# A change to a kernel

A Trainium2 kernel in Tile for eight cores. Each change is traced through the code before it is run; then its result is given, and at the end why.

## The inputs

From the reference program:

~~~python
kernel_name = 'mk_xattn_seq_d2_seqx_r4_8c29da'
~~~

The reference program's inputs, by name, type and shape, before any split over the cores:

~~~text
x: bfloat16 [2, 512, 320]
ctx_768: bfloat16 [2, 1024, 192]
L0_xattn_w_q: bfloat16 [320, 320]
L0_xattn_w_k: bfloat16 [192, 320]
L0_xattn_w_v: bfloat16 [192, 320]
L0_xattn_w_k_dis: bfloat16 [192, 320]
L0_xattn_w_v_dis: bfloat16 [192, 320]
L0_xattn_w_out: bfloat16 [320, 320]
L0_xattn_b_out: bfloat16 [320]
L1_xattn_Wq: bfloat16 [320, 320]
L1_xattn_Wk: bfloat16 [192, 320]
L1_xattn_Wv: bfloat16 [192, 320]
L1_xattn_Wo: bfloat16 [320, 320]
L1_xattn_bo: bfloat16 [320]
~~~

## The kernel

This version passes the check below.

~~~python
import contextlib
import concourse.bass as bass
from concourse import mybir
from concourse.kernels.custom_comms.operand import get_peer_info
from concourse.libnrt import PhysicalAddress, logical_to_physical_core_id
BF = mybir.dt.bfloat16
F32 = mybir.dt.float32
ALU = mybir.AluOpType
ACT = mybir.ActivationFunctionType
ET = mybir.EngineType
PS = bass.MemoryType.PSUM
EC = [(0, 112), (112, 112), (224, 96)]
SHIFT = 32.0
def input_shard_spec():
    return {
        "x": ("core_a", ("core_b", "hbm"), None),
        "ctx_768": ("core_a", None, None),
    }
def kernel(tc, ins, outs):
    nc = tc.nc
    out = outs[0]
    x, ctx = ins["x"], ins["ctx_768"]
    ctx0 = ctx[0, :, :]
    with (
        tc.tile_pool(name="const", bufs=1) as cp,
        tc.tile_pool(name="work", bufs=1) as wp,
        tc.tile_pool(name="pt", bufs=14) as ptp,
        tc.manual_schedule(),
        contextlib.ExitStack() as stack,
        contextlib.ExitStack() as kv_done,
    ):
        x_sb = cp.tile([128, 320], BF, name="x_sb")
        tok = cp.tile([128, 192], BF, name="tok")
        wq0 = cp.tile([112, 3, 320], BF, name="wq0")
        wkd = cp.tile([96, 2, 320], BF, name="wkd")
        wk0 = cp.tile([96, 2, 320], BF, name="wk0")
        wvd = cp.tile([96, 2, 320], BF, name="wvd")
        wv0 = cp.tile([96, 2, 320], BF, name="wv0")
        wout = cp.tile([80, 4, 320], BF, name="wout")
        ctx_sb = cp.tile([128, 2, 192], BF, name="ctx_sb")
        wk1 = cp.tile([96, 2, 384], BF, name="wk1")
        wq1 = cp.tile([112, 3, 384], BF, name="wq1")
        wv1 = cp.tile([96, 2, 320], BF, name="wv1")
        wo = cp.tile([128, 3, 320], BF, name="wo")
        b0 = cp.tile([128, 320], BF, name="b0")
        sel0 = cp.tile([128, 128], BF, name="sel0")
        k_sl = [cp.tile([128, 3, 256], BF, name=f"k{d}") for d in range(4)]
        v_sl = [cp.tile([128, 2, 20, 17], BF, name=f"v{d}") for d in range(4)]
        every = cp.tile([128, 8, 320], BF, name="every")
        kbd = cp.tile([80, 4, 2, 48], BF, name="kbd")
        vbd = cp.tile([80, 4, 2, 48], BF, name="vbd")
        def rows(eng, t, w):
            eng.dma_start(out=t[:, 0:2, 0:320], in_=w[0:224, :].rearrange("(c p) e -> p c e", p=112))
            eng.dma_start(out=t[0:96, 2, 0:320], in_=w[224:320, :])
        def dcs(eng, t, w):
            eng.dma_start(out=t[:, :, 0:320], in_=w[:, :].rearrange("(c p) e -> p c e", p=96))
        zero = cp.tile([128, 512], BF, name="zero")
        ones = cp.tile([128, 128], BF, name="ones")
        ot = cp.tile([128, 3, 128], BF, name="ot")
        ident = cp.tile([128, 128], BF, name="ident")
        nc.vector.memset(zero[:], 0.0)
        nc.vector.memset(tok[64:128, :], 0.0)
        nc.vector.memset(tok[32:64, :], 0.0)
        nc.vector.memset(b0[:], 0.0)
        nc.scalar.preload_act_table_set("natural_log_exp_and_others")
        quarter = nc.scalar.partition_id() % 4
        nc.sync.dma_start(out=x_sb[:], in_=x[0, :, :])
        nc.gpsimd.dma_start(out=tok[0:32, :], in_=ctx0[0:32, :])
        nc.gpsimd.dma_start(out=tok[32:48, :], in_=ctx0[1008:1024, :])
        nc.gpsimd.memset(ident[:], 1.0)
        nc.gpsimd.affine_select(out=ident[:], in_=ident[:], compare_op=ALU.is_equal, fill=0.0, base=0,
                                pattern=[[-1, 128]], channel_multiplier=1)
        rows(nc.sync, wq0, ins["L0_xattn_w_q"])
        dcs(nc.sync, wkd, ins["L0_xattn_w_k_dis"])
        dcs(nc.sync, wk0, ins["L0_xattn_w_k"])
        dcs(nc.sync, wvd, ins["L0_xattn_w_v_dis"])
        dcs(nc.sync, wv0, ins["L0_xattn_w_v"])
        nc.sync.dma_start(out=wout[:], in_=ins["L0_xattn_w_out"][:, :].rearrange("(c p) e -> p c e", p=80))
        nc.scalar.dma_start(out=ctx_sb[:], in_=ctx0[bass.ds(quarter * 256, 256), :].rearrange("(p b) c -> p b c", b=2))
        nc.sync.dma_start(out=b0[0:1, :], in_=ins["L0_xattn_b_out"][:].unsqueeze(0))
        nc.sync.dma_start(out=b0[1:2, :], in_=ins["L1_xattn_bo"][:].unsqueeze(0))
        dcs(nc.sync, wk1, ins["L1_xattn_Wk"])
        dcs(nc.sync, wv1, ins["L1_xattn_Wv"])
        rows(nc.sync, wq1, ins["L1_xattn_Wq"])
        mpar = cp.tile([80, 2], F32, name="mpar")
        nc.gpsimd.memset(mpar[:], 1.0)
        nc.gpsimd.affine_select(out=mpar[:, 1:2], in_=mpar[:, 1:2], compare_op=ALU.is_ge, fill=0.0, base=-40,
                                pattern=[[0, 1]], channel_multiplier=1)
        nc.gpsimd.affine_select(out=mpar[:, 0:1], in_=mpar[:, 0:1], compare_op=ALU.is_ge, fill=0.0, base=39,
                                pattern=[[0, 1]], channel_multiplier=-1)
        b16 = cp.tile([96, 6], BF, name="b16")
        nc.gpsimd.memset(b16[:], 2.0)
        nc.gpsimd.memset(b16[:, 2:3], 1.0)
        nc.gpsimd.memset(b16[:, 5:6], 1.0)
        nc.gpsimd.affine_select(out=b16[:], in_=b16[:], compare_op=ALU.is_ge, fill=0.0, base=0,
                                pattern=[[-16, 6]], channel_multiplier=1)
        nc.gpsimd.affine_select(out=b16[:], in_=b16[:], compare_op=ALU.is_ge, fill=0.0, base=15,
                                pattern=[[16, 6]], channel_multiplier=-1)
        mq = cp.tile([128, 8], F32, name="mq")
        nc.gpsimd.memset(mq[:], 1.0)
        nc.gpsimd.affine_select(out=mq[:], in_=mq[:], compare_op=ALU.is_ge, fill=0.0, base=0,
                                pattern=[[-16, 8]], channel_multiplier=1)
        nc.gpsimd.affine_select(out=mq[:], in_=mq[:], compare_op=ALU.is_ge, fill=0.0, base=15,
                                pattern=[[16, 8]], channel_multiplier=-1)
        nc.vector.memset(vbd[:, 2:4, :, :], 0.0)
        nc.vector.memset(ot[64:128, 0, :], 0.0)
        nc.vector.memset(wo[64:128, 0, :], 0.0)
        nc.vector.memset(ones[:], 1.0)
        nc.vector.memset(sel0[:], 0.0)
        nc.vector.memset(sel0[0:1, :], 1.0)
        nc.vector.memset(wk1[:, :, 320:384], 0.0)
        nc.vector.memset(wq1[:, :, 320:384], 0.0)
        nc.vector.memset(v_sl[0][:, :, :, 16:17], 1.0)
        def open_exchange():
            nonlocal kv
            nc.gpsimd.memset(every[:].rearrange("p r e -> p (r e)").bitcast(F32), 0.0)
            kv = kv_done.enter_context(tc.collective(
                replica_groups=[list(range(8))], sems=7,
                shared_outs=[t[:] for d in (1, 2, 3) for t in (k_sl[d], v_sl[d])] + [every[:]]))
            w1o = ins["L1_xattn_Wo"]
            nc.gpsimd.dma_start(out=wo[0:64, 0, :], in_=w1o[0:64, :])
            nc.gpsimd.dma_start(out=wo[:, 1:3, :], in_=w1o[64:320, :].rearrange("(c p) e -> p c e", p=128))
        kv = None
        xt = wp.tile([112, 3, 128], BF, name="xt")
        tokT = wp.tile([96, 2, 3, 16], BF, name="tokT")
        qt = wp.tile([80, 4, 128], BF, name="qt")
        e0t = wp.tile([96, 4, 128], BF, name="e0t")
        r0 = wp.tile([128, 4, 6], BF, name="r0")
        r16 = wp.tile([128, 4, 6, 16], BF, name="r16")
        p0 = wp.tile([96, 4, 128], BF, name="p0")
        vw = wp.tile([96, 4, 320], BF, name="vw")
        ctxT = wp.tile([96, 2, 256], BF, name="ctxT")
        x1t = wp.tile([112, 3, 128], BF, name="x1t")
        qbd = wp.tile([128, 5, 4, 128], BF, name="qbd")
        def q1_mm(ps, m):
            for j, (e0, n) in enumerate(EC):
                nc.tensor.matmul(ps, lhsT=wq1[0:n, j, m * 128:(m + 1) * 128], rhs=x1t[0:n, j, :],
                                 start=j == 0, stop=j == 2)
        psX = stack.enter_context(tc.tile_pool(name="psX", bufs=2, space=PS))
        def mbank(shape, dt=F32):
            return psX.tile(shape, dt, name="m", tag="m")
        with tc.tile_pool(name="psF", bufs=6, space=PS) as psF:
            def bank(shape, dt=F32):
                return psF.tile(shape, dt, name="f", tag="f")
            junk = mbank([128, 512])
            def warm(n, cols=512):
                for _ in range(n):
                    nc.tensor.matmul(junk[:, 0:cols], lhsT=zero[:, 0:128], rhs=zero[:, 0:cols], start=True, stop=True)
            warm(4)
            for j, (e0, n) in enumerate(EC):
                xps = bank([112, 128], BF)
                nc.tensor.transpose(xps[0:n, :], x_sb[:, e0:e0 + n], ident[:])
                (nc.vector.tensor_copy if j == 1 else nc.scalar.copy)(xt[0:n, j, :], xps[0:n, :])
            open_exchange()
            warm(2, 128)
            qps = [bank([80, 2, 128]) for _ in range(2)]
            def q0_mm(j, ms):
                n = EC[j][1]
                for m in ms:
                    nc.tensor.matmul(qps[m // 2][:, m % 2, :], lhsT=wq0[0:n, j, m * 80:(m + 1) * 80], rhs=xt[0:n, j, :],
                                     start=j == 0 and m % 2 == 0, stop=j == 2 and m % 2 == 1, skip_group_check=True)
            q0_mm(0, range(4))
            q0_mm(1, range(4))
            tps = bank([96, 2, 128], BF)
            for c in range(2):
                nc.tensor.transpose(tps[:, c, :], tok[:, c * 96:(c + 1) * 96], ident[:])
            nc.vector.tensor_copy(tokT[:], tps[:, :, 0:48].rearrange("p c (s t) -> p c s t", t=16))
            q0_mm(2, range(4))
            nc.scalar.copy(qt[:, 0:2, :], qps[0][:])
            nc.vector.tensor_copy(qt[:, 2:4, :], qps[1][:])
            del qps
            def tok_proj(wdis, wan, ms):
                ps = bank([80, 2, 3, 16])
                for w, ts in ((wdis, slice(0, 3, 2)), (wan, slice(1, 2))):
                    for i, m in enumerate(ms):
                        for c in range(2):
                            nc.tensor.matmul(ps[:, i, ts, :], lhsT=w[:, c, m * 80:(m + 1) * 80],
                                             rhs=tokT[:, c, ts, :], start=c == 0, stop=c == 1)
                return ps
            def spread(eng, bd, hf, ps):
                ms = slice(2 * hf, 2 * hf + 2)
                ps = ps[:].rearrange("p m s t -> p m (s t)")
                if eng is nc.scalar:
                    nc.scalar.copy(bd[0:40, ms, 0, :], ps[0:40])
                    nc.scalar.mul(bd[:, ms, 1, :], ps, mpar[:, 1:2])
                else:
                    eng.tensor_tensor(bd[:, ms, :, :], ps.unsqueeze(2).broadcast_to([80, 2, 2, 48]),
                                      mpar[:].unsqueeze(1).unsqueeze(3).broadcast_to([80, 2, 2, 48]), op=ALU.mult)
            spread(nc.vector, kbd, 0, tok_proj(wkd, wk0, (0, 1)))
            spread(nc.vector, kbd, 1, tok_proj(wkd, wk0, (2, 3)))
            def s0_half(hf):
                s = bank([96, 2, 128])
                for i in range(2):
                    m = 2 * hf + i
                    nc.tensor.matmul(s[:, i, :], lhsT=kbd[:, m, :, :], rhs=qt[:, m, :], start=True, stop=True)
                nc.scalar.activation(e0t[:, 2 * hf:2 * hf + 2, :], s[:], ACT.Exp, scale=float(40 ** -0.5))
            s0_half(0)
            spread(nc.vector, vbd, 0, tok_proj(wvd, wv0, (0, 1)))
            s0_half(1)
            vps = tok_proj(wvd, wv0, (2, 3))
            cps = mbank([96, 2, 2, 128], BF)
            def k1_chunks(ms, bank=bank):
                ps = bank([128, len(ms), 256])
                for i, m in enumerate(ms):
                    for c in range(2):
                        nc.tensor.matmul(ps[:, i, :], lhsT=wk1[:, c, m * 128:(m + 1) * 128], rhs=ctxT[:, c, :],
                                         start=c == 0, stop=c == 1)
                return lambda: nc.scalar.copy(k_sl[0][:, ms[0]:ms[0] + len(ms), :], ps[:])
            def vw_block(m):
                ps = bank([96, 320])
                nc.tensor.matmul(ps[:], lhsT=vbd[:, m, :, :], rhs=wout[:, m, :], start=True, stop=True)
                nc.scalar.copy(vw[:, m, :], ps[:])
            def l_half(hf):
                l = bank([128, 2, 6])
                for i in range(2):
                    nc.tensor.matmul(l[:, i, :], lhsT=e0t[:, 2 * hf + i, :], rhs=b16[:], start=True, stop=True)
                with nc.allow_low_precision("bf16 softmax normaliser"):
                    nc.vector.reciprocal(r0[:, 2 * hf:2 * hf + 2, :], l[:])
                nc.vector.tensor_copy(r16[:, 2 * hf:2 * hf + 2, :, :],
                                      r0[:, 2 * hf:2 * hf + 2, :].unsqueeze(3).broadcast_to([128, 2, 6, 16]))
            x1ps = [bank([112, 2, 128]), bank([96, 1, 128])]
            def x1_mm(lhs, rhs, first=False, last=False):
                for j, (e0, n) in enumerate(EC):
                    nc.tensor.matmul(x1ps[j // 2][0:n, j % 2, :], lhsT=lhs(e0, n), rhs=rhs, start=first and j != 1,
                                     stop=last and j != 0, skip_group_check=True)
            def rb_half(hf):
                rb = bank([96, 2, 128])
                for i in range(2):
                    nc.tensor.matmul(rb[:, i, :], lhsT=r16[:, 2 * hf + i, :, :], rhs=ident[:], start=True, stop=True)
                nc.vector.tensor_tensor(p0[:, 2 * hf:2 * hf + 2, :], e0t[:, 2 * hf:2 * hf + 2, :], rb[:], op=ALU.mult)
            l_half(0)
            for c in range(2):
                for b in range(2):
                    nc.tensor.transpose(cps[:, c, b, :], ctx_sb[:, b, c * 96:(c + 1) * 96], ident[:])
            spread(nc.scalar, vbd, 1, vps)
            vw_block(0)
            l_half(1)
            vw_block(1)
            x1_mm(lambda e0, n: x_sb[:, e0:e0 + n], ident[:], first=True)
            x1_mm(lambda e0, n: b0[:, e0:e0 + n], sel0[:])
            rb_half(0)
            vw_block(2)
            vw_block(3)
            rb_half(1)
            nc.scalar.copy(ctxT[:], cps[:].rearrange("p c b k -> p c (b k)"))
            for m in range(4):
                x1_mm(lambda e0, n: vw[:, m, e0:e0 + n], p0[:, m, :], last=m == 3)
            nc.vector.tensor_copy(x1t[:, 0:2, :], x1ps[0][:])
            nc.scalar.copy(x1t[0:96, 2, :], x1ps[1][:, 0, :])
            k1_chunks((0,))()
            k1_chunks((1,))()
            q1 = [bank([128, 128]), bank([128, 128]), mbank([128, 3, 128])]
            q1_mm(q1[0][:], 0)
            q1_mm(q1[1][:], 0)
            nc.scalar.mul(qbd[:, 0, 3, :], q1[1][:], mq[:, 3:4])
            nc.vector.tensor_tensor(qbd[:, 0, 0:3, :], q1[0][:].unsqueeze(1).broadcast_to([128, 3, 128]),
                                    mq[:, 0:3].unsqueeze(2).broadcast_to([128, 3, 128]), op=ALU.mult)
            for m in range(3):
                q1_mm(q1[2][:, m, :], m)
            k1_chunks((2,), mbank)()
        def pa_of(arm, r):
            root = arm.logical - arm.logical % 8
            return PhysicalAddress.from_phys(
                logical_to_physical_core_id(root + r, arm.node_id_4, trn_type="TRN2"), node_id=arm.node_id_4)
        def send(cc, arm, r, dst, src, sem):
            peer = get_peer_info(arm.pa, pa_of(arm, r))
            cc.remote_dma(dst, src, remote_sem=sem, pid=peer.peer_pid, routing_id=peer.peer_routing_id,
                          dma_engine_mask=peer.peer_dma_mask)
        def arrivals(arm, src, dst):
            return bin(get_peer_info(pa_of(arm, src), pa_of(arm, dst)).peer_dma_mask).count("1")
        with tc.tile_pool(name="psS", bufs=2, space=PS, reuse_waits="tile") as psS:
            def spread_q(g):
                hh = g % 2 * 4
                nc.vector.tensor_tensor(qbd[:, g, :, :], q1[2][:, g // 2, :].unsqueeze(1).broadcast_to([128, 4, 128]),
                                        mq[:, hh:hh + 4].unsqueeze(2).broadcast_to([128, 4, 128]), op=ALU.mult)
            x1h = wp.tile([128, 320], BF, name="x1h")
            x1l = wp.tile([128, 320], BF, name="x1l")
            def v1_block(b):
                ps = mbank([128, 320])
                for c in range(2):
                    nc.tensor.matmul(ps[:], lhsT=ctxT[:, c, b * 128:(b + 1) * 128], rhs=wv1[:, c, :],
                                     start=c == 0, stop=c == 1)
                nc.vector.tensor_copy(v_sl[0][:, b, :, 0:16], ps[:].rearrange("p (h d) -> p h d", d=16))
            def exchange():
                inc = set()
                for arm in tc.SwitchCoreId([ET.Pool], n=128):
                    rank = arm.logical % 8
                    for i, sl in enumerate((k_sl, v_sl)):
                        for d in (1, 2, 3):
                            to = rank // 4 * 4 + (rank + d) % 4
                            send(kv, arm, to, sl[d][:], sl[0][:], kv.sems[3 * i + d - 1])
                            inc.add(arrivals(arm, rank, to))
                (inc,) = inc
                for i, sl in enumerate((k_sl, v_sl)):
                    for d in (1, 2, 3):
                        kv.wait_inc(kv.sems[3 * i + d - 1], inc, acquire=[sl[d][:]])
            res = None
            def residual(part):
                nonlocal res
                if part == 0:
                    res = mbank([128, 320])
                    nc.tensor.matmul(res[:], lhsT=ident[:], rhs=x_sb[:], start=True, stop=False)
                    nc.tensor.matmul(res[:], lhsT=ones[:], rhs=b0[:], start=False, stop=False)
                for m in (0,) if part == 0 else (1, 2, 3):
                    nc.tensor.matmul(res[:], lhsT=p0[:, m, :], rhs=vw[:, m, :], start=False, stop=m == 3)
                if part == 1:
                    nc.vector.tensor_copy(x1h[:], res[:])
                    nc.vector.tensor_tensor(x1l[:], res[:], x1h[:], op=ALU.subtract)
                    res = None
            side = [
                [lambda: spread_q(1), lambda: spread_q(2), ],
                [lambda: spread_q(3), lambda: v1_block(0), lambda: spread_q(4), lambda: v1_block(1), exchange],
                [lambda: residual(0)],
                [lambda: residual(1)],
            ]
            units = ([(g, d, b) for d in (0, 1) for g in range(5) for b in range(2)] +
                     [(g, d, b) for g in range(5) for d in (2, 3) for b in range(2)])
            o_bf = wp.tile([128, 20, 16], BF, name="o_bf")
            rl = wp.tile([128, 20], F32, name="rl")
            och = [(0, 64), (64, 128), (192, 128)]
            o = None
            post = []
            def flip(ch):
                c0, n = och[ch]
                t = mbank([128, 128], BF)
                nc.tensor.transpose(t[0:n, :], o_bf[:].rearrange("p h d -> p (h d)")[:, c0:c0 + n], ident[:])
                nc.vector.tensor_copy(ot[0:n, ch, :], t[0:n, :])
            def finish_group(g):
                hs = slice(4 * g, 4 * g + 4)
                nc.vector.reciprocal(rl[:, hs], o[:, hs, 16])
                nc.vector.tensor_tensor(o_bf[:, hs, :], o[:, hs, 0:16],
                                        rl[:, hs].unsqueeze(2).broadcast_to([128, 4, 16]), op=ALU.mult)
                if g in (0, 2):
                    post.append(g // 2)
            def pv(limit):
                nonlocal o
                for _ in range(min(limit, len(pend))):
                    if o is None:
                        o = mbank([128, 20, 17])
                    g, d, b, p = pend.pop(0)
                    for j in range(4):
                        nc.tensor.matmul(o[:, 4 * g + j, :], lhsT=p[:, j, :], rhs=v_sl[d][:, b, 4 * g + j, :],
                                         start=(g, d, b, j) == (0, 0, 0, 0), stop=(d, b, j) == (3, 1, 3),
                                         skip_group_check=True)
                    if (d, b) == (3, 1):
                        finish_group(g)
                        break
            sizes = [2] + [3] * 12 + [2]
            pend, late = [], []
            pos = 0
            for t, n in enumerate(sizes):
                us = units[pos:pos + n]
                pos += n
                s = psS.tile([128, 3, 4, 128], F32, name="s", tag="s")
                for i, (g, d, b) in enumerate(us):
                    nc.tensor.matmul(s[:, i, :, :], lhsT=k_sl[d][:, g // 2, b * 128:(b + 1) * 128],
                                     rhs=qbd[:, g, :, :], start=True, stop=True)
                p = ptp.tile([128, 3, 4, 128], BF, name="p")
                nc.scalar.activation(p[:, 0:n, :, :], s[:, 0:n, :, :], ACT.Exp, scale=0.25, bias=-SHIFT)
                while post:
                    flip(post.pop(0))
                for f in side[t] if t < len(side) else ():
                    f()
                pv(6)
                pend.extend(late)
                late = [(g, d, b, p[:, i, :, :]) for i, (g, d, b) in enumerate(us)]
            fin = [mbank([128, 160]), psS.tile([128, 3, 512], F32, name="fin", tag="s")]
            fin_out = [fin[0][:], fin[1][:, 0, 0:160]]
            def fin_mm(i, lhs, w, first=False, last=False):
                nc.tensor.matmul(fin_out[i], lhsT=lhs, rhs=w[:, 160 * i:160 * i + 160], start=first, stop=last)
            def fin_begin(i):
                fin_mm(i, ident[:], x1h, first=True)
                fin_mm(i, ident[:], x1l)
                for ch in range(2):
                    fin_mm(i, ot[:, ch, :], wo[:, ch, :])
            pv(6)
            fin_begin(0)
            pend.extend(late)
            pv(6)
            fin_begin(1)
            while pend:
                pv(6)
            nc.tensor.matmul(fin[1][:, 1, 0:128], lhsT=o_bf[:, 12:20, :], rhs=ident[:], start=True, stop=True)
            nc.vector.tensor_copy(ot[:, 2, :], fin[1][:, 1, 0:128])
            for i in range(2):
                fin_mm(i, ot[:, 2, :], wo[:, 2, :], last=True)
            mine = wp.tile([128, 320], BF, name="mine")
            nc.vector.tensor_copy(mine[:, 0:160], fin_out[0])
            nc.scalar.copy(mine[:, 160:320], fin_out[1])
        out_v = out.rearrange("b (r p) e -> p (b r) e", p=128)
        for arm in tc.SwitchCoreId([ET.Pool], n=128):
            rank = arm.logical % 8
            if rank == 0:
                kv.wait_inc(kv.sems[6], sum(arrivals(arm, r, 0) for r in range(1, 8)), acquire=[every[:]])
            else:
                send(kv, arm, 0, every[:, rank, :], mine[:], kv.sems[6])
        kv_done.close()
        nc.sync.dma_start(out=out_v[:, 0, :], in_=mine[:])
        nc.scalar.dma_start(out=out_v[:, 1:8, :], in_=every[:, 1:8, :])
~~~

## The check

Each version is built for the chip and then run in the instruction-level simulator with its race detector on. The run must end, and the outputs must be finite and agree with the reference within bounds. A version can fail by a data race, a semaphore race, a deadlock, NaN or inf, wrong values, a read of memory that it has not written, or a refusal by the build. The simulator fills memory that was never written with NaN and refuses most reads of bytes that still belong to an earlier tile. Tile gives a tile its slot at its first write; tiles of one tag take their slots in the order in which the code first writes them, while other ready work may be reordered; a deadlock over slots is found when the kernel is built. The race detector takes semaphore waits and drains, with what follows from them, as order. Queue order serves between TensorE's matmuls and transposes, except in the row-tile case below; on another engine it does not order a compute instruction's write after an earlier compute instruction's read, whatever the distance. It also counts as data races, when nothing orders them, two engines on one PSUM bank and 32-partition quadrant, reads included; two matmuls from different row tiles of one tiling mode into one bank and quadrant; and two Pool instructions in which different Q7 cores both read or both write the same 16 partitions, the cores being counted from each operand's start partition. A wait on an engine's compute instruction covers its earlier compute instructions. Most reads of SBUF or PSUM bytes last written under another tensor's name are refused, padding included.

## Change 1, to the kernel above

~~~diff
--- before.py
+++ after.py
@@ -205,7 +205,7 @@
                     for c in range(2):
                         nc.tensor.matmul(ps[:, i, :], lhsT=wk1[:, c, m * 128:(m + 1) * 128], rhs=ctxT[:, c, :],
                                          start=c == 0, stop=c == 1)
-                return lambda: nc.scalar.copy(k_sl[0][:, ms[0]:ms[0] + len(ms), :], ps[:])
+                return lambda: (nc.vector.tensor_copy if 2 in ms else nc.scalar.copy)(k_sl[0][:, ms[0]:ms[0] + len(ms), :], ps[:])
             def vw_block(m):
                 ps = bank([96, 320])
                 nc.tensor.matmul(ps[:], lhsT=vbd[:, m, :, :], rhs=wout[:, m, :], start=True, stop=True)
@@ -218,12 +218,10 @@
                     nc.vector.reciprocal(r0[:, 2 * hf:2 * hf + 2, :], l[:])
                 nc.vector.tensor_copy(r16[:, 2 * hf:2 * hf + 2, :, :],
                                       r0[:, 2 * hf:2 * hf + 2, :].unsqueeze(3).broadcast_to([128, 2, 6, 16]))
-            x1ps = [bank([112, 2, 128]), bank([96, 1, 128])]
             def x1_mm(lhs, rhs, first=False, last=False):
                 for j, (e0, n) in enumerate(EC):
-                    nc.tensor.matmul(x1ps[j // 2][0:n, j % 2, :], lhsT=lhs(e0, n), rhs=rhs, start=first and j != 1,
-                                     stop=last and j != 0, skip_group_check=True)
-            def rb_half(hf):
+                    nc.tensor.matmul(x1ps[j][0:n, :], lhsT=lhs(e0, n), rhs=rhs, start=first, stop=last)
+            def rb_half(hf, bank=bank):
                 rb = bank([96, 2, 128])
                 for i in range(2):
                     nc.tensor.matmul(rb[:, i, :], lhsT=r16[:, 2 * hf + i, :, :], rhs=ident[:], start=True, stop=True)
@@ -236,28 +234,32 @@
             vw_block(0)
             l_half(1)
             vw_block(1)
+            rb_half(0)
+            vw_block(2)
+            rb_half(1, mbank)
+            vw_block(3)
+            x1ps = [bank([112, 128]) for _ in range(3)]
             x1_mm(lambda e0, n: x_sb[:, e0:e0 + n], ident[:], first=True)
             x1_mm(lambda e0, n: b0[:, e0:e0 + n], sel0[:])
-            rb_half(0)
-            vw_block(2)
-            vw_block(3)
-            rb_half(1)
             nc.scalar.copy(ctxT[:], cps[:].rearrange("p c b k -> p c (b k)"))
             for m in range(4):
                 x1_mm(lambda e0, n: vw[:, m, e0:e0 + n], p0[:, m, :], last=m == 3)
-            nc.vector.tensor_copy(x1t[:, 0:2, :], x1ps[0][:])
-            nc.scalar.copy(x1t[0:96, 2, :], x1ps[1][:, 0, :])
+            for j, (e0, n) in enumerate(EC):
+                (nc.scalar.copy if j == 1 else nc.vector.tensor_copy)(x1t[0:n, j, :], x1ps[j][0:n, :])
             k1_chunks((0,))()
-            k1_chunks((1,))()
-            q1 = [bank([128, 128]), bank([128, 128]), mbank([128, 3, 128])]
+            q1 = [mbank([128, 128]), bank([128, 128]), mbank([128, 2, 128])]
             q1_mm(q1[0][:], 0)
             q1_mm(q1[1][:], 0)
             nc.scalar.mul(qbd[:, 0, 3, :], q1[1][:], mq[:, 3:4])
-            nc.vector.tensor_tensor(qbd[:, 0, 0:3, :], q1[0][:].unsqueeze(1).broadcast_to([128, 3, 128]),
-                                    mq[:, 0:3].unsqueeze(2).broadcast_to([128, 3, 128]), op=ALU.mult)
-            for m in range(3):
-                q1_mm(q1[2][:, m, :], m)
-            k1_chunks((2,), mbank)()
+            k1_chunks((1,))()
+            for m in (1, 2):
+                q1_mm(q1[2][:, m - 1, :], m)
+            def spread_q(g, js=range(4)):
+                q = q1[0][:] if g < 2 else q1[2][:, g // 2 - 1, :]
+                hh, n = g % 2 * 4, len(js)
+                nc.vector.tensor_tensor(qbd[:, g, 0:n, :], q.unsqueeze(1).broadcast_to([128, n, 128]),
+                                        mq[:, hh:hh + n].unsqueeze(2).broadcast_to([128, n, 128]), op=ALU.mult)
+            spread_q(0, range(3))
         def pa_of(arm, r):
             root = arm.logical - arm.logical % 8
             return PhysicalAddress.from_phys(
@@ -269,10 +271,6 @@
         def arrivals(arm, src, dst):
             return bin(get_peer_info(pa_of(arm, src), pa_of(arm, dst)).peer_dma_mask).count("1")
         with tc.tile_pool(name="psS", bufs=2, space=PS, reuse_waits="tile") as psS:
-            def spread_q(g):
-                hh = g % 2 * 4
-                nc.vector.tensor_tensor(qbd[:, g, :, :], q1[2][:, g // 2, :].unsqueeze(1).broadcast_to([128, 4, 128]),
-                                        mq[:, hh:hh + 4].unsqueeze(2).broadcast_to([128, 4, 128]), op=ALU.mult)
             x1h = wp.tile([128, 320], BF, name="x1h")
             x1l = wp.tile([128, 320], BF, name="x1l")
             def v1_block(b):
@@ -308,8 +306,10 @@
                     nc.vector.tensor_tensor(x1l[:], res[:], x1h[:], op=ALU.subtract)
                     res = None
             side = [
-                [lambda: spread_q(1), lambda: spread_q(2), ],
-                [lambda: spread_q(3), lambda: v1_block(0), lambda: spread_q(4), lambda: v1_block(1), exchange],
+                [lambda: spread_q(1), lambda: k1_chunks((2,), mbank)(), lambda: spread_q(2)],
+                [lambda: spread_q(3), lambda: spread_q(4)],
+                [lambda: v1_block(0)],
+                [lambda: v1_block(1), exchange],
                 [lambda: residual(0)],
                 [lambda: residual(1)],
             ]
@@ -345,7 +345,7 @@
                     if (d, b) == (3, 1):
                         finish_group(g)
                         break
-            sizes = [2] + [3] * 12 + [2]
+            sizes = [2, 2] + [3] * 11 + [2, 1]
             pend, late = [], []
             pos = 0
             for t, n in enumerate(sizes):
~~~

### Trace

1. Hunks in order.
 - `k1_chunks`: the evacuation goes to VectorE when chunk 2 is in `ms`. It touches `k_sl[0]`.
 - `x1ps` becomes three tiles of tag "f", written from a later point, each with its own start and stop. `rb_half` gets a `bank` argument.
 - `rb_half` and `vw_block` are reordered, and `rb_half(1, mbank)` takes tag "m". The `x1t` copies are split into three.
 - `q1[0]` moves to tag "m" and `q1[2]` shrinks to `[128, 2, 128]`. `spread_q` moves up and picks its source by `g`.
 - `side` goes from four to six entries. The two `v1_block` calls go to entries 2 and 3, `exchange` to 3, and chunk 2 of K to entry 0.
 - `sizes` becomes `[2, 2] + [3] * 11 + [2, 1]`.

2. K evacuation on VectorE. The operand is an fp32 PSUM read to a bf16 SBUF write, which the Trainium skill's PSUM page allows VectorE. The source tile is alone in its bank. The destination slice `k_sl[0][:, 2:3, :]` matches `ps` of `[128, 1, 256]`. This is legal.

3. `x1ps` groups. Is a `first` clear destructive now? Each of the three chunks has its own tile, padded to one bank, so the zero region of a start covers only that chunk. The matmuls run x_sb (start), b0, then four vw terms, with stop at m == 3. Rows 0:112, 0:112 and 0:96 are written, and the three copies read exactly `x1ps[j][0:n, :]`. `x1t[0:n, j, :]` is all that `q1_mm` reads. Closed by the line `start=first, stop=last`.

4. Tag "m", two slots, up to the loop. First writes run junk (slot A), cps (slot B), the `rb` of half 1, `q1[0]`, `q1[2]`.
 - Does `rb` of half 1 wait for something written later? It needs one free slot. Junk's last use is `warm(2, 128)`, far earlier, so A is free.
 - `q1[0]` and `q1[2]` come after the `p0` product has read `rb` and after the `ctxT` copy has read cps. Both slots are free by then and no cycle forms.
 - In entry 0, `spread_q(1)` is the last reader of `q1[0]`. The `k1_chunks((2,), mbank)` that follows takes that slot.
 - `q1[2]` ends with `spread_q(4)` in entry 1.

5. Tag "f", six slots. The three `x1ps` tiles appear after the `l`, `vw` and first `rb` tiles, all of which have readers written earlier. `k1_chunks((0,))`, `q1[1]` and `k1_chunks((1,))` follow, each evacuated at once or soon. No tile waits on a reader that is written behind it.

6. `spread_q` indices. g = 0, 1 use `q1[0]`, the m = 0 chunk. g = 2, 3 use `q1[2][:, 0]`, filled with m = 1. g = 4 uses `q1[2][:, 1]`, filled with m = 2. For g = 0, VectorE writes heads 0:3 and ScalarE writes head 3 from `q1[1]`, a separate tile. `hh` and `n` give `mq[:, 0:3]`, `mq[:, 0:4]` or `mq[:, 4:8]`. These agree with the old expansion.

7. `sizes` by hand. 2 + 2 + 33 + 2 + 1 = 40 units, the length of `units`.
 - t = 0: (0,0,0), (0,0,1).
 - t = 1: (1,0,0), (1,0,1).
 - t = 2: (2,0,0), (2,0,1), (3,0,0).
 - t = 3: (3,0,1), (4,0,0), (4,0,1).
 - t = 4 starts at index 10, (0,1,0).

 Score operands: `qbd` g = 1 is written in entry 0, before t = 1. g = 2 and 3 are written by the end of entry 1, before t = 2. g = 4 and K chunk 2 are written before t = 3. `k_sl[1]` is first read at t = 4, after the `exchange` of entry 3. The score side closes.

8. Is the value side also in time? In iteration t the order is `f()` over `side[t]`, then `pv(6)`, then `pend.extend(late)`, then `late = ...`.
 - t = 0: `pend` is empty, so `pv` does nothing. `late` becomes the two units of t = 0.
 - t = 1: entry 1 runs `spread_q(3)` and `spread_q(4)`. `pend` is still empty at `pv`; afterwards it holds (0,0,0), (0,0,1).
 - t = 2: entry 2 runs only `v1_block(0)`. Then `pv(6)` takes min(6, 2) = 2 units.

 The first reads `v_sl[0][:, 0, j, :]`, which `v1_block(0)` has just written. The second, (0,0,1), reads `rhs=v_sl[d][:, b, 4 * g + j, :]`, that is `v_sl[0][:, 1, 0:4, :]`.

9. Who writes `v_sl[0][:, 1, :, 0:16]` before that? The initial `nc.vector.memset(v_sl[0][:, :, :, 16:17], 1.0)` covers column 16 only. The other writer is `v1_block(1)`, through `v_sl[0][:, b, :, 0:16]`, and it now stands in entry 3, called at t = 3. `exchange` writes `v_sl[1..3]` on the peers, not `v_sl[0]`. So four matmuls at t = 2 read 16 of 17 columns that nothing has written.

 Could dependency tracking put the write first? The read is written before the write, so the later write can only be ordered after it, as a write after a read. In the old table both V blocks stood in entry 1, ahead of the same `pv` at t = 2. The delay therefore moved block 1 past its first reader.

10. Effect of that read. `v_sl[0]` is in a bufs = 1 pool under its own name, so no earlier tile's data is expected there; the bytes are simply unwritten, and the simulator holds NaN in them. The matmul for (0,0,1) accumulates into `o[:, 0:4, :]`, and later terms cannot remove it. This happens on every core and every schedule.

11. Remaining places.
 - "m" slots after the loop starts: the t = 2 `v1_block(0)` and `o` take the two slots, then `v1_block(1)`, `res`, the flips and `fin[0]` share the one that `o` does not hold. No cycle.
 - `p` tiles: 15 iterations against 14 buffers. The fifteenth reuses the first slot, whose readers ran at t = 2.
 - Tail: t = 12 ends at unit 37. g = 2 finishes in the `pv` of t = 13, and its flip runs at t = 14, before `fin_begin(0)`. After the loop `pv` takes units 36 to 38, then 39 finishes g = 4. `ot` is complete where it is read.
 - `exchange`: K chunk 2 and both V blocks precede the sends, and the semaphores are unchanged.

12. Forecast. One fault is certain: the `pv` of t = 2 reads `v_sl[0][:, 1, 0:4, 0:16]` before `v1_block(1)` writes it. It is a read of never-written SBUF, with NaN in `o` as its consequence. Slots, semaphores and banks close. The read itself comes first, so the forecast is a read of unwritten memory, with a NaN report as the nearest alternative.

Verdict before the run: it reads memory that it has not written, or goes out of bounds (chance of passing: 3 in 100).

### Result

The version read memory that it had not written, or went out of bounds.

~~~text
concourse.bass_interp.WorkerFailure: Worker process crashed during simulation: 1 (exit code 1), 2 (exit code 1), 3 (exit code 1), 4 (exit code 1), 5 (exit code 1), 6 (exit code 1), 7 (exit code 1), 8 (exit code 1)
Worker 1 raised RuntimeError: Attempt to read data for sbuf tensor v0_124 (id: 25) accessed memory that's partially uninitialized
(The other workers' errors are in this exception's `raised`, and on stderr.)
~~~

## Trying a fix

Step 9 of the trace found this fault. `v0_124` in Worker 1's message is `v_sl[0]`, named `v0`; it is partially uninitialized because block 1 lacks columns 0:16 at the `pv(6)` of t = 2. `v1_block(1)` must therefore move into entry 2 of `side`.

~~~diff
--- before.py
+++ after.py
@@ -309,6 +309,6 @@
                 [lambda: spread_q(1), lambda: k1_chunks((2,), mbank)(), lambda: spread_q(2)],
                 [lambda: spread_q(3), lambda: spread_q(4)],
-                [lambda: v1_block(0)],
-                [lambda: v1_block(1), exchange],
+                [lambda: v1_block(0), lambda: v1_block(1)],
+                [exchange],
                 [lambda: residual(0)],
                 [lambda: residual(1)],
~~~

Both V blocks are now written before the first `pv` with work, at t = 2. The two "m" slots are then free, since `q1[0]` ended in entry 0 and `q1[2]` in entry 1; `o` follows once a V block is copied. `exchange` stays ahead of the `k_sl[1]` read at t = 4. A hidden fault in the reordered tiles or in the 15-step tail remains the main risk, and it looks small. Chance of passing: 91 in 100.

The patched version passed the check.

The run confirms that both V blocks now precede the `pv(6)` of t = 2; the patched version was not run on a chip. The patch cures the fault and gives up the one-entry spacing between the blocks; `exchange` stays in entry 3. "must therefore move into entry 2" is too strong: entry 0 or 1 also stands ahead of that read.

## Why change 1 failed

The check requires most SBUF reads, this matmul's `rhs` among them, to find their bytes written, and a write placed later in the code cannot supply them. Before the change both V blocks stood in entry 1, ahead of the `pv` of t = 2.

On a chip (not run) the code settles it: leftover bytes would stand in for V block 1 in `o`, so the output would be wrong.

The trace in hindsight. The forecast was right, and by the true cause. Steps 8 and 9 decided it: the trip count of `pend` and the search for a writer of block 1. The count of 40 units holds. One number is loose: in step 11, 37 is the count of units scored by the end of t = 12, and by the index that the same bullet uses for units 36 to 38 the last of them is 36. Nothing in the forecast rests on it.

What step 11 says of the reuse of a `p` buffer by the fifteenth iteration, the tail and `exchange` holds for the patched version, where that buffer's readers still run at t = 2. Its slot order at t = 2 differs from the one step 11 traced: both V blocks now come before `o`, and that order passed; the one that step 11 traced was never run to its end. The run showed no second fault.

To carry over. When producers are moved to later entries of a software-pipelined table, trace the queue of pending units for the first trips and check, block by block, that each read still follows the writes of the bytes that it reads.
